# A change to a kernel

A Trainium2 kernel in raw Bass. Each change is traced through the code before it is run; then its result is given, and at the end why.

## The inputs

From the reference program:

~~~python
kernel_name = 'mk_gnn_preln_d1_gnn_r8_6d69e6'
~~~

The reference program's inputs, by name, type and shape:

~~~text
x: float32 [6250, 64]
src: int32 [200000]
dst: int32 [200000]
edge_attr_8: float32 [200000, 8]
L0_gnn_pp_W1: float32 [64, 64]
L0_gnn_pp_b1: float32 [64]
L0_gnn_pp_W2: float32 [64, 64]
L0_gnn_pp_b2: float32 [64]
L0_gnn_pi_W1: float32 [128, 64]
L0_gnn_pi_b1: float32 [64]
L0_gnn_pi_W2: float32 [64, 64]
L0_gnn_pi_b2: float32 [64]
L0_gnn_pi_W3: float32 [64, 512]
L0_gnn_ii_W1: float32 [64, 64]
L0_gnn_ii_b1: float32 [64]
L0_gnn_ii_W2: float32 [64, 64]
L0_gnn_ii_b2: float32 [64]
~~~

## The kernel

This version passes the check below. Parts that the changes do not touch are left out, as marked.

~~~python
from contextlib import ExitStack
import numpy as np
import concourse.bass as bass
from concourse import mybir
def program(nc, x, src, dst, edge_attr, pp_W1, pp_b1, pp_W2, pp_b2, pi_W1, pi_b1, pi_W2, pi_b2, pi_W3,
            ii_W1, ii_b1, ii_W2, ii_b2, out, u_tab, v_tab, loc_tab):
    f32, i32, u32, bf16 = mybir.dt.float32, mybir.dt.int32, mybir.dt.uint32, mybir.dt.bfloat16
    ALU, ACT, AX = mybir.AluOpType, mybir.ActivationFunctionType, mybir.AxisListType
    N, D = x.shape
    E, NB = edge_attr.shape
    P = 128
    EPS = 1e-5
    NPP = 50
    NP = N // NPP
    PAIRS = NPP // 2
    CHUNKS = [(q, min(4, PAIRS - q)) for q in range(0, PAIRS, 4)]
    HALVES = [(q, min(2, PAIRS - q)) for q in range(0, PAIRS, 2)]
    C_STARTS = 6
    HPC = 2
    TILES = 4
    GE = P * TILES
    UN = 4
    NG = -(-E // (GE * UN)) * UN
    ITERS = NG // UN
    FULL = E // GE
    PART = (E - FULL * GE) // TILES
    RB = 4
    RQ = NG // RB
    W = 64
    BW = 512
    NBLK = -(-N // BW)
    F = NB * D
    FC = F // P
    NBT = TILES * NB
    QT = P // TILES
    AHEAD = 2
    NR = 4
    EARLY = 6
    PIECE = -(-FULL // (len(HALVES) + EARLY))
    PIECES = [(lo, min(lo + PIECE, FULL)) for lo in range(0, FULL, PIECE)]
    assert NP * NPP == N and RQ * RB == NG and RQ <= P and PART * TILES + FULL * GE == E and F == FC * P
    assert 3 * NB <= QT and 2 * D == P and 2 * W == P
    ctx = ExitStack()
    with ctx:
        def sb(name, shape, dt=f32):
            return ctx.enter_context(nc.sbuf_tensor(name, shape, dt))
        def sem(name):
            return ctx.enter_context(nc.semaphore(name))
        def sems(name, n):
            return [sem(f"{name}{i}") for i in range(n)]
        x_sb = sb("x_sb", [NP, NPP * D])
        basis = sb("basis", [P, (NG + AHEAD) * NBT])
        src_e = sb("src_e", [P, (NG + UN) * TILES], i32)
        dst_e = sb("dst_e", [P, NG * TILES])
# ... lines 55 to 67 left out
        s_bias = sb("s_bias", [P, 1])
        fast = sb("fast", [1, 1], i32)
        idx_u = sb("idx_u", [P, UN, TILES], i32)
        idx_v = sb("idx_v", [P, TILES], i32)
        u_rows = sb("u_rows", [P, UN, TILES, D])
        v_rows = sb("v_rows", [P, TILES, 3, D], bf16)
        v_win = sb("v_win", [P, UN, 2, D], bf16)
        loc_bc = sb("loc_bc", [P, UN, GE], bf16)
        hot_t = sb("hot_t", [P, 2, GE], bf16)
        hot = sb("hot", [P, UN, TILES, W])
        s_sb = sb("s_sb", [P, TILES, D])
        st_sb = sb("st_sb", [P, 4, GE])
        b_parts = sb("b_parts", [P, UN, TILES, QT], bf16)
        b_rest = sb("b_rest", [P, 2, 2 * NBT])
        bt_sb = sb("bt_sb", [P, 2, P], bf16)
        o_sb = sb("o_sb", [P, 2, FC, GE])
        tt_sb = sb("tt_sb", [P, 2, 2 * P])
        t_sb = sb("t_sb", [P, 2, TILES, D + 1])
# ... lines 86 to 106 left out
        v_rest = tt_sb[0:NP, :, :].rearrange("p r (i d) -> p r i d", d=D)
        rowst = sb("rowst", [RQ, 4, RB])
        span1 = sb("span1", [1, 1])
        base_f = sb("base_f", [1, NG])
        ones1 = sb("ones1", [1, P])
        loc_rows = sb("loc_rows", [RQ, RB, TILES, P], bf16)
        src_rows = sb("src_rows", [RQ, RB, GE])
        dst_rows = sb("dst_rows", [RQ, RB, GE])
        src_raw = src_rows[:, :, :].bitcast(i32)
        dst_raw = dst_rows[:, :, :].bitcast(i32)
        dst_cut = st_sb[0:RQ, :, :]
        node_area = o_sb[0:NP, :, :, :].rearrange("p a c e -> p (a c e)")
        xn = node_area[:, 0:NPP * D].rearrange("p (i d) -> p i d", d=D)
# ... lines 120 to 123 left out
        spread_ps = ctx.enter_context(nc.psum_tensor("spread_ps", [P, TILES, FC * P], f32))
        bank = [spread_ps[:, i, :] for i in range(TILES)] + [
            ctx.enter_context(nc.psum_tensor(f"bank{i}", [P, 512], f32))[:, :] for i in range(TILES, 8)]
        vt_ps = bank[4]
        ut_ps, bt_ps = bank[5][:, 0:2 * P], bank[5][:, 2 * P:3 * P]
        z_ps, t_ps = bank[6][:, 0:2 * P], bank[6][:, 2 * P:2 * P + TILES * D]
        seg_ps = bank[7][0:D + 1, 0:W]
        x_in = sem("x_in")
        weights_in = sem("weights_in")
        padded = sem("padded")
        zeroed = sem("zeroed")
        consts = sem("consts")
        rows_in = sem("rows_in")
        rows_f = sem("rows_f")
        basis_in = sem("basis_in")
        ln = sem("ln")
        sq_done = sem("sq_done")
        normed_v = sem("normed_v")
        prep = sem("prep")
        wprep_pe = sem("wprep_pe")
        wprep_act = sem("wprep_act")
        spread_made = sem("spread_made")
        loc_made = sem("loc_made")
        ht_ps_ready = sem("ht_ps_ready")
        ht_ready = sem("ht_ready")
        a_ps_ready = sem("a_ps_ready")
        a_ready = sem("a_ready")
        uv_ps_ready = sem("uv_ps_ready")
# ... lines 152 to 160 left out
        starts_read = sem("starts_read")
        flag_ready = sem("flag_ready")
        held = sem("held")
        idx_ready = sems("idx_ready", UN)
# ... lines 165 to 204 left out
        stored = sem("stored")
        block = ctx.enter_context(nc.Block())
        def slot(u, lag):
            return (u - lag) % UN
        def count(it, u, lag):
            return it + 2 + (u - lag) // UN
        def dma_count(it, u, lag):
            return it + 1 + (u - lag) // UN
        def has(u, lag, first, last):
            return (not first or u >= lag) and (not last or u < lag)
        N_TAB = [16 * len(HALVES[i::NR]) * 2 for i in range(NR)]
        N_WEIGHT_DMAS = 17
        @block.sync
        def _(sp):
            xv = x.rearrange("(p i) d -> p (i d)", i=NPP)
            sp.dma_start(x_sb[:, :], xv).then_inc(x_in, 16)
            sp.wait_ge(padded, 1)
            for raw, idx in ((dst_raw, dst), (src_raw, src)):
                whole = (RB - 1) * RQ
                sp.dma_start(raw[:, 0:RB - 1, :], idx[0:whole * GE].rearrange(
                    "(b q e) -> q b e", b=RB - 1, e=GE)).then_inc(rows_in, 16)
                sp.dma_start(raw[0:FULL - whole, RB - 1, :], idx[whole * GE:FULL * GE].rearrange(
                    "(q e) -> q e", e=GE)).then_inc(rows_in, 16)
                sp.dma_start(raw[FULL - whole:FULL - whole + 1, RB - 1, 0:E - FULL * GE],
                             idx[FULL * GE:E].rearrange("(q e) -> q e", q=1)).then_inc(rows_in, 16)
            bv = basis[:, :].rearrange("p (g f) -> p g f", f=NBT)
            def load_basis(k):
                lo, hi = PIECES[k]
                sp.dma_start(bv[:, lo:hi, :], edge_attr[lo * GE:hi * GE, :].rearrange(
                    "(g p j) b -> p g (j b)", p=P, j=TILES)).then_inc(basis_in, 16)
            sp.wait_ge(weights_in, 16 * N_WEIGHT_DMAS)
            for k in range(EARLY):
                load_basis(k)
            u_v = u_tab.rearrange("(p i) d -> p i d", i=NPP)
            v_v = v_tab.rearrange("(p i) w d -> p i (w d)", i=NPP)
            for h, (q0, n) in enumerate(HALVES):
                sp.wait_ge(uv_ready, h + 1)
                sp.dma_start(u_v[:, 2 * q0:2 * (q0 + n), :], u_out[:, h % NR, 0:2 * n, :]).then_inc(
                    tables_out[h % NR], 16)
                sp.wait_ge(v_split, h + 1)
                sp.dma_start(v_v[:, 2 * q0:2 * (q0 + n), :],
                             v_parts[:, h % NR, 0:2 * n, :, :].rearrange("p i w d -> p i (w d)")
                             ).then_inc(tables_out[h % NR], 16)
                if EARLY + h < len(PIECES):
                    load_basis(EARLY + h)
                if h == len(HALVES) // 2:
                    sp.wait_ge(loc_made, 1)
                    sp.dma_start(loc_tab.rearrange("(b q) e -> q b e", b=RB),
                                 loc_rows[:, :, :, :].rearrange("q b j p -> q b (j p)")).then_inc(loc_out, 16)
            sp.dma_start(bv[0:PART, FULL, :], edge_attr[FULL * GE:E, :].rearrange(
                "(p j) b -> p (j b)", j=TILES)).then_inc(basis_in, 16)
            for i in range(NR):
                sp.wait_ge(tables_out[i], N_TAB[i])
            sp.wait_ge(loc_out, 16)
            sp.wait_ge(starts_read, 3)
            sp.wait_ge(flag_ready, 1)
            is_fast = sp.value_load(fast[0:1, 0:1], min_val=0, max_val=1)
            def body(it, first, last):
                for u in range(UN):
                    if has(u, 0, first, last):
                        start = sp.value_load(base_row[0:1, bass.ds(it * UN + u, 1)], min_val=0, max_val=N - W)
                        if not first:
                            sp.wait_ge(hot_t_ready[u], count(it, u, UN))
                        sp.dma_start(loc_bc[:, u, :], loc_tab[bass.ds(it * UN + u, 1), :].to_broadcast(
                            [P, GE])).then_inc(loc_in[u], 16)
                        if not first:
                            sp.wait_ge(vt_ready[u], count(it, u, UN))
                        sp.dma_start(v_win[0:W, u, :, :], v_tab[bass.ds(start, W), 0:2, :]).then_inc(v_in[u], 16)
                        sp.dma_start(v_win[W:P, u, 0, :], v_tab[bass.ds(start, W), 2, :]).then_inc(v_in[u], 16)
            with sp.If(is_fast):
                body(0, True, False)
                with sp.Fori(1, ITERS) as it:
                    body(it, False, False)
            ov = out.rearrange("(p i) d -> p (i d)", i=NPP)
            half = 24 * D
            sp.wait_ge(y_ready, 3)
            sp.dma_start(ov[:, 0:half], x_sb[:, 0:half]).then_inc(stored, 16)
            sp.wait_ge(y_ready, 7)
            sp.dma_start(ov[:, half:], x_sb[:, half:]).then_inc(stored, 16)
            sp.wait_ge(stored, 32)
        @block.gpsimd
        def _(pool):
            nc.gpsimd.memset(w1[:], 0.0)
            nc.gpsimd.memset(src_raw[:, RB - 1, :], 0)
            nc.gpsimd.memset(dst_raw[:, RB - 1, :], N)
            nc.gpsimd.memset(basis[:, FULL * NBT:], 0.0)
            pool.drain().then_inc(padded, 1)
            nc.gpsimd.memset(ident[:], 0.0).then_inc(zeroed, 1)
            pool.wait_ge(zeroed, 1)
            nc.gpsimd.affine_select(out=ident[:], in_=ident[:], compare_op=ALU.not_equal, fill=1.0, base=0,
                                    pattern=[[-1, P]], channel_multiplier=1).then_inc(consts, 1)
            nc.gpsimd.memset(ones1[:], 1.0)
            nc.gpsimd.memset(uvw[:], 0.0)
            nc.gpsimd.iota(iota_i[:, 0:1], pattern=[[0, 1]], base=0, channel_multiplier=1)
            pool.drain().then_inc(consts, 1)
            nc.gpsimd.iota(iota_f[:], pattern=[[1, BW]], base=0, channel_multiplier=0,
                           allow_small_or_imprecise_dtypes=True)
            nc.gpsimd.memset(v_win[:], 0.0)
            nc.gpsimd.memset(b_parts[:], 0.0)
            nc.gpsimd.memset(t_sb[:], 1.0)
            nc.gpsimd.memset(src_e[:, NG * TILES:], 0)
            nc.gpsimd.memset(acc[:], 0.0)
            pool.drain().then_inc(consts, 1)
            pool.wait_ge(rows_in, 96)
            nc.gpsimd.tensor_copy(dst_rows[:, :, :], dst_raw).then_inc(rows_f, 1)
            nc.gpsimd.tensor_copy(src_rows[:, :, :], src_raw).then_inc(rows_f, 1)
            pool.wait_ge(prep, 2)
            for b in range(RB):
                nc.gpsimd.tensor_scalar(loc_rows[:, b, :, :], dst_rows[:, b, :].rearrange("q (p j) -> q j p", j=TILES),
                                        rowst[:, 2, b:b + 1], None, ALU.subtract)
            pool.drain().then_inc(loc_made, 1)
            for i in range(NR):
                pool.wait_ge(tables_out[i], N_TAB[i])
            pool.wait_ge(flag_ready, 1)
            is_fast = pool.value_load(fast[0:1, 0:1], min_val=0, max_val=1)
            def body(it, first, last):
                for u in range(UN):
                    if has(u, 0, first, last):
                        pool.wait_ge(idx_ready[u], dma_count(it, u, 0))
                        if not first:
                            pool.wait_ge(ut_ps_ready[u], count(it, u, UN))
                        pool.sem_inc(held, 1)
                        for j in range(TILES):
                            pool.indirect_dma_start(
                                out=u_rows[:, u, j, :], out_offset=None, in_=u_tab[:, :],
                                in_offset=bass.IndirectOffsetOnAxis(ap=idx_u[:, u, j:j + 1].bitcast(u32), axis=0),
                            ).then_inc(u_in[u], 16)
            with pool.If(is_fast):
                body(0, True, False)
                with pool.Fori(1, ITERS) as it:
                    body(it, False, False)
            with pool.Else():
                v_lines = v_tab.rearrange("n w d -> n (w d)")
                with pool.Fori(0, NG) as g:
                    pool.wait_ge(g_idx, g + 1)
                    pool.sem_inc(held, 1)
                    for j in range(TILES):
                        pool.indirect_dma_start(
                            out=u_rows[:, 0, j, :], out_offset=None, in_=u_tab[:, :],
                            in_offset=bass.IndirectOffsetOnAxis(ap=idx_u[:, 0, j:j + 1].bitcast(u32), axis=0),
                        ).then_inc(g_rows, 16)
                        pool.indirect_dma_start(
                            out=v_rows[:, j, :, :].rearrange("p w d -> p (w d)"), out_offset=None, in_=v_lines,
                            in_offset=bass.IndirectOffsetOnAxis(ap=idx_v[:, j:j + 1].bitcast(u32), axis=0),
                        ).then_inc(g_rows, 16)
        @block.scalar
        def _(act):
# ... lines 352 to 376 left out
            def u_v_rows(h):
                n = HALVES[h][1]
                uv = bank[3 + h % 2][0:NP, 0:n * 4 * D].rearrange("p (i w d) -> p i w d", w=2, d=D)
                act.wait_ge(uv_ps_ready, h + 1)
                if h >= NR:
                    act.wait_ge(tables_out[h % NR], 32 * (h // NR))
                nc.scalar.copy(v_parts[:, h % NR, 0:2 * n, 0, :], uv[:, :, 1, :]).then_inc(v_first, 1)
                nc.scalar.copy(u_out[:, h % NR, 0:2 * n, :], uv[:, :, 0, :]).then_inc(uv_ready, 1)
            def v_second(h):
                n = HALVES[h][1]
                act.wait_ge(v_rested, h + 1)
                nc.scalar.copy(v_parts[:, h % NR, 0:2 * n, 2, :], v_rest[:, h % 2, 0:2 * n, :]).then_inc(v_first, 1)
            for c in range(len(CHUNKS) + 2):
                if c < len(CHUNKS):
                    n = CHUNKS[c][1] * NP
                    act.wait_ge(ht_ps_ready, c + 1)
                    if c >= 2:
                        act.wait_ge(a_ps_ready, c - 1)
                    nc.scalar.activation(h_t[:, c % 2, 0:n], bank[c % 2][:, 0:n], ACT.Relu).then_inc(ht_ready, 1)
                if 1 <= c <= len(CHUNKS):
                    k = c - 1
                    n = CHUNKS[k][1] * NP
# ... lines 399 to 402 left out
                    nc.scalar.activation(a_t[:, k % 2, 0:n], bank[(2, 5)[k % 2]][:, 0:n], ACT.Tanh,
                                         bias=b1col[:, 0:1]).then_inc(a_ready, 1)
                if c >= 2:
                    for h in range(HPC * (c - 2), min(HPC * (c - 1), len(HALVES))):
                        u_v_rows(h)
                        if h >= 1:
                            v_second(h - 1)
                    for k in range(2 * (c - 2), min(2 * (c - 1), 2 * TILES)):
                        act.wait_ge(cols_ps, k + 1)
                        dest = (src_gj if k < TILES else dst_gj)[:, :, k % TILES]
                        nc.scalar.copy(dest, bank[6 + k % 2][:, 0:NG]).then_inc(cols_read, 1)
            v_second(len(HALVES) - 1)
            act.wait_ge(consts, 3)
            act.wait_ge(flag_ready, 1)
            is_fast = act.value_load(fast[0:1, 0:1], min_val=0, max_val=1)
            def tanh_z(r):
                return nc.scalar.activation(tt_sb[:, r, :], z_ps, ACT.Tanh, bias=z_bias[:, 0:1])
            def copy_t(r):
                return nc.scalar.copy(t_sb[:, r, :, 0:D].rearrange("p (h q) c -> p q h c", h=2),
                                      t_ps.rearrange("p (q h c) -> p q h c", q=2, h=2))
            def copy_st(dest):
                tiles = dest.rearrange("p (q j e) -> p j q e", q=2, j=2)
                for j in range(2):
                    part = slice(j * D, (j + 1) * D)
                    for h in range(2):
                        last = nc.scalar.activation(tiles[h * D:(h + 1) * D, j], ut_ps[part].rearrange(
                            "p (q e) -> p q e", q=2), ACT.Identity, bias=s_bias[part, 0:1])
                return last
            def body(it, first, last):
                for u in range(UN):
                    if has(u, 0, first, last):
                        act.wait_ge(bt_ps_ready[u], count(it, u, 0))
                        if has(u, 2, first, False):
                            act.wait_ge(spread_ready[slot(u, 2)], count(it, u, 2))
                        nc.scalar.copy(bt_sb[:, u % 2, :], bt_ps).then_inc(bt_ready[u], 1)
                        nc.scalar.copy(idx_u[:, u, :], src_e[:, bass.ds(((it + 1) * UN + u) * TILES, TILES)]
                                       ).then_inc(idx_ready[u], 1)
                        if has(u, 2, first, False):
                            act.wait_ge(s2_ready[slot(u, 2)], count(it, u, 2))
                        copy_st(ut_sb[:, u % 2, :]).then_inc(ut_ready[u], 1)
                    if has(u, 2, first, last):
                        k = slot(u, 2)
                        act.wait_ge(z_ready[k], count(it, u, 2))
                        if has(u, 4, first, False):
                            act.wait_ge(t_ps_ready[slot(u, 4)], count(it, u, 4))
                        tanh_z(k % 2).then_inc(tt_ready[k], 1)
                        act.wait_ge(t_ps_ready[k], count(it, u, 2))
                        if has(u, 4, first, False):
                            act.wait_ge(seg_ready[slot(u, 4)], count(it, u, 4))
                        copy_t(k % 2).then_inc(t_ready[k], 1)
            with act.If(is_fast):
                for k in range(UN):
                    for s in (tt_ready, ut_ready, t_ready, bt_ready):
                        act.sem_inc(s[k], 1)
                body(0, True, False)
                with act.Fori(1, ITERS) as it:
                    body(it, False, False)
                body(ITERS, False, True)
            with act.Else():
                with act.Fori(0, NG) as g:
                    act.wait_ge(g_ps, g + 1)
                    copy_st(s2_sb[:, 0, :])
# ... lines 465 to 471 left out
        def _(dve):
# ... lines 473 to 478 left out
            nc.vector.tensor_tensor(stats[:, 0, :], bn[:, :, 1], bn[:, :, 4], ALU.add)
            nc.vector.tensor_tensor(stats[:, 1, :], bn[:, :, 1], bn[:, :, 4], ALU.subtract)
            nc.vector.tensor_tensor(stats[:, 2, :], bn[:, :, 2], bn[:, :, 5], ALU.add).then_inc(ln, 1)
            dve.wait_ge(ln, 2)
            nc.vector.scalar_tensor_tensor(out=stats[:, 5, :], in0=stats[:, 1, :], scalar=0.25,
                                           in1=stats[:, 1, :], op0=ALU.mult, op1=ALU.mult)
            nc.vector.tensor_scalar(stats[:, 2, :], stats[:, 2, :], 1.0 / D, EPS, ALU.mult, ALU.add)
            nc.vector.tensor_scalar(stats[:, 0, :], stats[:, 0, :], 0.5, None, ALU.mult).then_inc(ln, 1)
            dve.wait_ge(ln, 3)
            nc.vector.tensor_tensor(stats[:, 3, :], stats[:, 2, :], stats[:, 5, :], ALU.add).then_inc(ln, 2)
            dve.wait_ge(consts, 2)
            nc.vector.tensor_copy(ident_b[:], ident[:])
            nc.vector.tensor_scalar(iota_i[:, 1:2], iota_i[:, 0:1], W - 1, None, ALU.bitwise_and)
            nc.vector.tensor_scalar(iota_i[:, 0:1], iota_i[:, 0:1], NB - 1, None, ALU.bitwise_and).then_inc(ln, 1)
            dve.wait_ge(ln, 6)
            nc.vector.tensor_copy(iota_p[:], iota_i[:, 1:2])
# ... lines 495 to 498 left out
            for c, (q0, n) in enumerate(CHUNKS):
                for i in range(2 * q0, 2 * (q0 + n)):
                    last = nc.vector.tensor_scalar(xn[:, i, :], x3[:, i, :], stats[:, 0, i:i + 1],
                                                   stats[:, 5, i:i + 1], ALU.subtract, ALU.mult)
                last.then_inc(normed_v, 1)
            dve.wait_ge(ln, 7)
            dve.wait_ge(consts, 3)
            nc.vector.tensor_scalar(spread[:], iota_f[:, 0:NB].unsqueeze(2).to_broadcast([P, NB, D]),
                                    iota_8[:, 0:1], None, ALU.is_equal).then_inc(spread_made, 1)
            def split_v(halves):
                for h in halves:
                    n = HALVES[h][1]
                    uv = bank[3 + h % 2][0:NP, 0:n * 4 * D].rearrange("p (i w d) -> p i w d", w=2, d=D)
                    r, parts = v_rest[:, h % 2, 0:2 * n, :], v_parts[:, h % NR, 0:2 * n]
                    dve.wait_ge(v_first, 2 * h + 1)
                    dve.wait_ge(uv_ready, h + 1)
                    if h >= 2:
                        dve.wait_ge(v_split, h - 1)
                    nc.vector.tensor_tensor(r, uv[:, :, 1, :], parts[:, :, 0, :], ALU.subtract).then_inc(v_rested, 1)
            def finish_v(halves):
                for h in halves:
                    n = HALVES[h][1]
                    r, parts = v_rest[:, h % 2, 0:2 * n, :], v_parts[:, h % NR, 0:2 * n]
                    dve.wait_ge(v_first, min(2 * h + 3, 2 * len(HALVES)))
                    nc.vector.tensor_tensor(parts[:, :, 1, :], r, parts[:, :, 2, :], ALU.subtract).then_inc(v_split, 1)
            dve.wait_ge(rows_f, 1)
            nc.vector.tensor_reduce(out=rowst[:, 0, :], in_=dst_rows[:], axis=AX.X, op=ALU.min).then_inc(prep, 1)
            dve.wait_ge(prep, 1)
            nc.vector.tensor_scalar(rowst[:, 2, :], rowst[:, 0, :], float(N - W), None, ALU.min).then_inc(prep, 1)
            nc.vector.scalar_tensor_tensor(out=dst_cut, in0=dst_rows[:], scalar=float(N), in1=dst_rows[:],
                                           op0=ALU.is_lt, op1=ALU.mult).then_inc(prep, 1)
            dve.wait_ge(prep, 3)
            nc.vector.tensor_reduce(out=rowst[:, 1, :], in_=dst_cut, axis=AX.X, op=ALU.max).then_inc(prep, 1)
            dve.wait_ge(prep, 4)
            nc.vector.tensor_tensor(rowst[:, 3, :], rowst[:, 1, :], rowst[:, 2, :], ALU.subtract).then_inc(prep, 1)
            def windows():
                dve.wait_ge(starts_ps, 1)
                nc.vector.tensor_reduce(out=span1[:, 0:1], in_=bank[6][0:1, 0:NG], axis=AX.X,
                                        op=ALU.max).then_inc(starts_read, 1)
                nc.vector.tensor_copy(base_f[:], bank[7][0:1, 0:NG]).then_inc(starts_read, 1)
                dve.wait_ge(starts_read, 1)
                nc.vector.tensor_scalar(fast[:], span1[:, 0:1], float(W), None, ALU.is_lt).then_inc(flag_ready, 1)
                nc.vector.tensor_copy(base_row[:], bank[7][0:1, 0:NG]).then_inc(starts_read, 1)
            for h in range(len(HALVES)):
                split_v([h])
                if h >= 1:
                    finish_v([h - 1])
                if h == HPC * (C_STARTS - 1) - 1:
                    windows()
            finish_v([len(HALVES) - 1])
            dve.wait_ge(cols_read, 2 * TILES)
            dve.wait_ge(starts_ps, 2)
            nc.vector.tensor_tensor(loc_e[:, :].rearrange("p (g j) -> p g j", j=TILES), dst_gj,
                                    bank[6][:, 0:NG].unsqueeze(2).to_broadcast([P, NG, TILES]),
                                    ALU.subtract).then_inc(starts_read, 1)
            dve.wait_ge(starts_read, 4)
            dve.wait_ge(consts, 3)
            dve.wait_ge(flag_ready, 1)
            is_fast = dve.value_load(fast[0:1, 0:1], min_val=0, max_val=1)
            def products(r):
                return nc.vector.tensor_tensor(
                    o_sb[:, r, :, :].rearrange("p c (j e) -> p j c e", j=TILES),
                    s2_sb[:, r, :].rearrange("p (j e) -> p j e", j=TILES).unsqueeze(2).to_broadcast(
                        [P, TILES, FC, P]),
                    spread_ps[:, :, :].rearrange("p j (c e) -> p j c e", c=FC), ALU.mult)
            def split_views(s):
                return b_parts[:, s:s + 2, :, :], b_rest[:, s // 2, :].rearrange("p (s t b) -> p s t b", s=2, b=NB)
            def split_values(n):
                return basis[:, bass.ds(n * NBT, 2 * NBT)].rearrange("p (s t b) -> p s t b", s=2, b=NB)
            def split_first(n, s, used):
                parts, _ = split_views(s)
                if used is not None:
                    dve.wait_ge(bt_ps_ready[s + 1], used)
                nc.vector.tensor_copy(parts[:, :, :, 0:NB], split_values(n)).then_inc(part1[s], 1)
            def split_rest(n, s, made):
                parts, left = split_views(s)
                dve.wait_ge(part1[s], made)
                nc.vector.tensor_tensor(left, split_values(n), parts[:, :, :, 0:NB], ALU.subtract
                                        ).then_inc(rest[s], 1)
            def split_second(s, made):
                parts, left = split_views(s)
                dve.wait_ge(rest[s], made)
                nc.vector.tensor_copy(parts[:, :, :, NB:2 * NB], left).then_inc(part2[s], 1)
            def split_third(s, made):
                parts, left = split_views(s)
                dve.wait_ge(part2[s], made)
                nc.vector.tensor_tensor(parts[:, :, :, 2 * NB:3 * NB], left, parts[:, :, :, NB:2 * NB],
                                        ALU.subtract).then_inc(part3[s], 1)
            def body(it, first, last):
                for u in range(UN):
                    n = it * UN + u
                    if has(u, 4, first, last):
                        k = slot(u, 4)
                        start = dve.value_load(base_row[0:1, bass.ds(n - UN, 1)], min_val=0, max_val=N - W)
                        window = acc[:, bass.ds(start, W)]
                        if has(u, 5, first, False):
                            dve.wait_ge(acc_done[slot(u, 5)], count(it, u, 5))
                        dve.wait_ge(seg_ready[k], count(it, u, 4))
                        nc.vector.tensor_tensor(window, window, seg_ps, ALU.add).then_inc(acc_done[k], 1)
                    split = u % 2 == 1 and has(u, 0, first, last)
                    if split:
                        split_first(n + 1, (u + 1) % UN,
                                    None if first and u + 2 < UN else count(it, u + 2, UN))
                    if has(u, 1, first, last):
                        k = slot(u, 1)
                        dve.wait_ge(ut_ready[k], count(it, u, 1))
                        dve.wait_ge(vt_ready[k], count(it, u, 1))
                        if has(u, 3, first, False):
                            dve.wait_ge(o_ready[slot(u, 3)], count(it, u, 3))
                        nc.vector.tensor_tensor(s2_sb[:, k % 2, :], ut_sb[:, k % 2, :], vt_ps,
                                                ALU.add).then_inc(s2_ready[k], 1)
                    if split:
                        split_rest(n + 1, (u + 1) % UN, count(it, u + 1, 0))
                    if has(u, 0, first, last):
                        dve.wait_ge(loc_in[u], 16 * dma_count(it, u, 0))
                        if has(u, 2, first, False):
                            dve.wait_ge(vt_ready[slot(u, 2)], count(it, u, 2))
                        nc.vector.tensor_scalar(hot_t[:, u % 2, :], loc_bc[:, u, :], iota_p[:, 0:1], None,
                                                ALU.is_equal).then_inc(hot_t_ready[u], 1)
                    if split:
                        split_second((u + 1) % UN, count(it, u + 1, 0))
                    if has(u, 2, first, last):
                        k = slot(u, 2)
                        if has(u, 6, first, False):
                            dve.wait_ge(seg_ready[k], count(it, u, 6))
                        nc.vector.tensor_tensor(
                            hot[:, k, :, :],
                            loc_e[:, bass.ds((n - 2) * TILES, TILES)].unsqueeze(2).to_broadcast([P, TILES, W]),
                            iota_f[:, 0:W].unsqueeze(1).to_broadcast([P, TILES, W]),
                            ALU.is_equal).then_inc(hot_ready[k], 1)
                    if split:
                        split_third((u + 1) % UN, count(it, u + 1, 0))
                    if has(u, 1, first, last):
                        k = slot(u, 1)
                        dve.wait_ge(s2_ready[k], count(it, u, 1))
                        if has(u, 3, first, False):
                            dve.wait_ge(z_ready[slot(u, 3)], count(it, u, 3))
                        dve.wait_ge(spread_ready[k], count(it, u, 1))
                        products(k % 2).then_inc(o_ready[k], 1)
            with dve.If(is_fast):
                for k in range(UN):
                    for s in (hot_t_ready, hot_ready, s2_ready, part1, rest, part2, part3, o_ready, acc_done):
                        dve.sem_inc(s[k], 1)
                for k in range(UN):
                    nc.vector.tensor_copy(idx_u[:, k, :], src_e[:, k * TILES:(k + 1) * TILES]
                                          ).then_inc(idx_ready[k], 1)
                dve.wait_ge(basis_in, 16 * (len(PIECES) + 1))
                split_first(0, 0, None)
                split_rest(0, 0, 2)
                split_second(0, 2)
                split_third(0, 2)
                body(0, True, False)
                with dve.Fori(1, ITERS) as it:
                    body(it, False, False)
                body(ITERS, False, True)
                for k in range(UN):
                    dve.wait_ge(acc_done[k], ITERS + 1)
            with dve.Else():
                dve.wait_ge(basis_in, 16 * (len(PIECES) + 1))
                dve.sem_inc(g_seg, 1)
                with dve.Fori(0, NG) as g:
                    nc.vector.tensor_copy(idx_u[:, 0, :], src_e[:, bass.ds(g * TILES, TILES)])
                    nc.vector.tensor_copy(idx_v[:], dst_e[:, bass.ds(g * TILES, TILES)])
                    nc.vector.tensor_copy(dcur[:], dst_e[:, bass.ds(g * TILES, TILES)])
                    values = basis[:, bass.ds(g * NBT, NBT)].rearrange("p (t b) -> p t b", b=NB)
                    parts = b_parts[:, 0, :, :]
                    left = b_rest[:, 0, 0:NBT].rearrange("p (t b) -> p t b", b=NB)
                    nc.vector.tensor_copy(parts[:, :, 0:NB], values)
                    dve.drain()
                    nc.vector.tensor_scalar(idx_v[:], idx_v[:], float(N - 1), None, ALU.min).then_inc(g_idx, 1)
                    nc.vector.tensor_tensor(left, values, parts[:, :, 0:NB], ALU.subtract)
                    dve.drain()
                    nc.vector.tensor_copy(parts[:, :, NB:2 * NB], left)
                    dve.drain()
                    nc.vector.tensor_tensor(parts[:, :, 2 * NB:3 * NB], left, parts[:, :, NB:2 * NB],
                                            ALU.subtract).then_inc(g_parts, 1)
                    dve.wait_ge(g_rows, (g + 1) * (2 * TILES * 16))
                    nc.vector.tensor_tensor(s_sb[:], u_rows[:, 0], v_rows[:, :, 0, :], ALU.add)
# ... lines 677 to 683 left out
                    dve.sem_inc(held, 1)
                    with dve.Fori(0, NBLK) as blk:
                        dve.wait_ge(g_seg, g * NBLK + blk + 1)
                        for j in range(TILES):
                            last = nc.vector.tensor_scalar(hot_blk[:, j, :], iota_f[:], dcur[:, j:j + 1], None,
                                                           ALU.is_equal)
                        last.then_inc(g_hot, 1)
                        dve.drain()
                        nc.vector.tensor_scalar(dcur[:], dcur[:], -float(BW), None, ALU.add)
                        dve.wait_ge(g_seg, g * NBLK + blk + 2)
                        nc.vector.tensor_tensor(acc[:, bass.ds(blk * BW, BW)], acc[:, bass.ds(blk * BW, BW)],
# ... lines 695 to 697 left out
            for c in range(7):
                n = min(8, NPP - 8 * c) * D
                dve.wait_ge(y_ps, c + 1)
                nc.vector.tensor_tensor(x_sb[:, c * 512:c * 512 + n], x_sb[:, c * 512:c * 512 + n],
                                        bank[c][0:NP, 0:n], ALU.add).then_inc(y_ready, 1)
        @block.tensor
        def _(pe):
            TWICE = (slice(0, D), slice(D, P))
            pe.wait_ge(consts, 2)
            pe.wait_ge(weights_in, 16 * N_WEIGHT_DMAS)
            for k in range(3):
# ... lines 709 to 731 left out
            def columns(k):
                rows = src_rows if k < TILES else dst_rows
                pe.wait_ge(rows_f, 2)
                if k >= 2:
                    pe.wait_ge(cols_read, k - 1)
                for b in range(RB):
                    last = nc.tensor.transpose(
                        bank[6 + k % 2][:, b * RQ:(b + 1) * RQ],
                        rows[:, b, :].rearrange("q (p j) -> q j p", j=TILES)[:, k % TILES, :], ident[0:RQ, 0:RQ])
                last.then_inc(cols_ps, 1)
            def starts():
                pe.wait_ge(prep, 5)
                pe.wait_ge(cols_read, 2 * TILES)
                for b in range(RB):
                    for r, k in ((3, 6), (2, 7)):
                        last = nc.tensor.transpose(bank[k][0:1, b * RQ:(b + 1) * RQ], rowst[:, r, b:b + 1],
                                                   ident[0:RQ, 0:RQ])
                last.then_inc(starts_ps, 1)
            for c in range(len(CHUNKS) + 2):
                if c < len(CHUNKS):
                    q0, n = CHUNKS[c]
                    pe.wait_ge(normed_v, c + 1)
# ... lines 754 to 760 left out
                    last.then_inc(ht_ps_ready, 1)
                if 1 <= c <= len(CHUNKS):
                    k = c - 1
                    n = CHUNKS[k][1] * NP
# ... lines 765 to 769 left out
                if c >= 2:
                    k = c - 2
                    pe.wait_ge(a_ready, k + 1)
                    pe.wait_ge(wprep_act, 3)
                    for h in range(HPC * k, min(HPC * (k + 1), len(HALVES))):
                        q0, n = HALVES[h]
                        if h >= 2:
                            pe.wait_ge(uv_ready, h - 1)
# ... lines 778 to 783 left out
                        last.then_inc(uv_ps_ready, 1)
                    for k in range(2 * (c - 2), min(2 * (c - 1), 2 * TILES)):
                        columns(k)
                    if c == C_STARTS:
# ... lines 788 to 793 left out
            pe.wait_ge(spread_made, 1)
            pe.wait_ge(uv_ready, len(HALVES))
            pe.wait_ge(v_split, len(HALVES))
            pe.wait_ge(consts, 3)
            pe.wait_ge(flag_ready, 1)
            is_fast = pe.value_load(fast[0:1, 0:1], min_val=0, max_val=1)
            def transpose_rows(rows):
                for q in range(2):
                    last = nc.tensor.transpose(ut_ps[:, q * P:(q + 1) * P],
                                               rows[:, 2 * q:2 * q + 2, :].rearrange("p j k -> p (j k)"), ident[:])
                return last
            def transpose_parts(k):
                return nc.tensor.matmul(bt_ps, b_parts[:, k, :, :].rearrange("p t q -> p (t q)"), ident_b[:],
                                        start=True, stop=True)
            def spread_basis(r):
                for c in range(FC):
                    for j in range(TILES):
                        q = slice(QT * j, QT * j + 3 * NB)
                        last = nc.tensor.matmul(spread_ps[:, j, c * P:(c + 1) * P],
                                                spread[q, 2 * c:2 * c + 2, :].rearrange("p b k -> p (b k)"),
                                                bt_sb[q, r, :], start=True, stop=True)
                return last
            def z_group(r):
                for c in range(FC):
                    for h in range(2):
                        last = nc.tensor.matmul(z_ps[h * D:(h + 1) * D, 0:2 * P], g_sb[:, c, :],
                                                o_sb[:, r, c, 2 * h * P:(2 * h + 2) * P],
                                                start=(c == 0), stop=(c == FC - 1))
                return last
            def t_transposes(r):
                for q in range(2):
                    last = nc.tensor.transpose(t_ps[:, q * P:(q + 1) * P], tt_sb[:, r, q * P:(q + 1) * P], ident[:])
                return last
            def body(it, first, last_pass):
                for u in range(UN):
                    if has(u, 0, first, last_pass):
                        pe.wait_ge(u_in[u], 64 * dma_count(it, u, 0))
                        if has(u, 1, first, False):
                            pe.wait_ge(ut_ready[slot(u, 1)], count(it, u, 1))
                        transpose_rows(u_rows[:, u]).then_inc(ut_ps_ready[u], 1)
                        pe.wait_ge(part3[u - u % 2], count(it, u, 0))
                        transpose_parts(u).then_inc(bt_ps_ready[u], 1)
                    if has(u, 1, first, last_pass):
                        k = slot(u, 1)
                        pe.wait_ge(bt_ready[k], count(it, u, 1))
                        if has(u, 2, first, False):
                            pe.wait_ge(o_ready[slot(u, 2)], count(it, u, 2))
                        spread_basis(k % 2).then_inc(spread_ready[k], 1)
                    if has(u, 2, first, last_pass):
                        k = slot(u, 2)
                        pe.wait_ge(o_ready[k], count(it, u, 2))
                        if has(u, 3, first, False):
                            pe.wait_ge(t_ready[slot(u, 3)], count(it, u, 3))
                        z_group(k % 2).then_inc(z_ready[k], 1)
                    if has(u, 0, first, last_pass):
                        pe.wait_ge(v_in[u], 32 * dma_count(it, u, 0))
                        if has(u, 1, first, False):
                            pe.wait_ge(s2_ready[slot(u, 1)], count(it, u, 1))
                        pe.wait_ge(hot_t_ready[u], count(it, u, 0))
                        for w in range(2):
                            for half in TWICE:
                                last = nc.tensor.matmul(vt_ps[half, :], v_win[:, u, w, :], hot_t[:, u % 2, :],
                                                        start=(w == 0), stop=(w == 1))
                        last.then_inc(vt_ready[u], 1)
                    if has(u, 3, first, last_pass):
                        k = slot(u, 3)
                        pe.wait_ge(t_ready[k], count(it, u, 3))
                        pe.wait_ge(hot_ready[k], count(it, u, 3))
                        if has(u, 4, first, False):
                            pe.wait_ge(acc_done[slot(u, 4)], count(it, u, 4))
                        for j in range(TILES):
                            last = nc.tensor.matmul(seg_ps, t_sb[:, k % 2, j, :], hot[:, k, j, :],
                                                    start=(j == 0), stop=(j == TILES - 1))
                        last.then_inc(seg_ready[k], 1)
                    if has(u, 2, first, last_pass):
                        k = slot(u, 2)
                        pe.wait_ge(tt_ready[k], count(it, u, 2))
                        t_transposes(k % 2).then_inc(t_ps_ready[k], 1)
# ... lines 872 to 906 left out
NAMES = ["x", "src", "dst", "edge_attr_8"] + ["L0_gnn_" + n for n in (
    "pp_W1", "pp_b1", "pp_W2", "pp_b2", "pi_W1", "pi_b1", "pi_W2", "pi_b2", "pi_W3", "ii_W1", "ii_b1", "ii_W2",
    "ii_b2")]
def kernel(**inputs):
# ... lines 911 to 914 left out
    aps = [nc.dram_tensor(n, arrays[n].shape, mybir.dt.from_np(arrays[n].dtype), kind="ExternalInput").ap()
# ... lines 916 to 918 left out
    out = nc.dram_tensor("out", (n_nodes, d), f32, kind="ExternalOutput").ap()
    u_tab = nc.dram_tensor("u_tab", (n_nodes, d), f32).ap()
    v_tab = nc.dram_tensor("v_tab", (n_nodes, 3, d), mybir.dt.bfloat16).ap()
    loc_tab = nc.dram_tensor("loc_tab", (392, 512), mybir.dt.bfloat16).ap()
# ... lines 923 to 926 left out
~~~

## The check

Each version is built for the chip and then run in the instruction-level simulator with its race detector on. The run must end, and the outputs must be finite and agree with the reference within bounds. A version can fail by a data race, a semaphore race, a deadlock, NaN or inf, wrong values, a read of memory that it has not written, or a refusal by the build. The simulator fills memory that was never written with NaN and refuses most reads of bytes that still belong to an earlier tile.

## Change 1, to the kernel above

~~~diff
--- before.py
+++ after.py
@@ -35,10 +35,12 @@
     QT = P // TILES
     AHEAD = 2
     NR = 4
-    EARLY = 6
-    PIECE = -(-FULL // (len(HALVES) + EARLY))
+    EARLY, LATE, NEED = 6, 5, 4
+    HALF_PIECES = 6
+    PIECE = -(-FULL // (EARLY + HALF_PIECES + LATE))
     PIECES = [(lo, min(lo + PIECE, FULL)) for lo in range(0, FULL, PIECE)]
     assert NP * NPP == N and RQ * RB == NG and RQ <= P and PART * TILES + FULL * GE == E and F == FC * P
+    assert (EARLY + HALF_PIECES) * PIECE >= UN * NEED + AHEAD and len(PIECES) > EARLY + HALF_PIECES
     assert 3 * NB <= QT and 2 * D == P and 2 * W == P
     ctx = ExitStack()
     with ctx:
@@ -245,20 +247,23 @@
                 sp.dma_start(v_v[:, 2 * q0:2 * (q0 + n), :],
                              v_parts[:, h % NR, 0:2 * n, :, :].rearrange("p i w d -> p i (w d)")
                              ).then_inc(tables_out[h % NR], 16)
-                if EARLY + h < len(PIECES):
+                if h < HALF_PIECES:
                     load_basis(EARLY + h)
                 if h == len(HALVES) // 2:
                     sp.wait_ge(loc_made, 1)
                     sp.dma_start(loc_tab.rearrange("(b q) e -> q b e", b=RB),
                                  loc_rows[:, :, :, :].rearrange("q b j p -> q b (j p)")).then_inc(loc_out, 16)
-            sp.dma_start(bv[0:PART, FULL, :], edge_attr[FULL * GE:E, :].rearrange(
-                "(p j) b -> p (j b)", j=TILES)).then_inc(basis_in, 16)
+            sp.wait_ge(flag_ready, 1)
+            is_fast = sp.value_load(fast[0:1, 0:1], min_val=0, max_val=1)
+            sp.wait_ge(starts_read, 3)
+            def load_basis_rest():
+                for k in range(EARLY + HALF_PIECES, len(PIECES)):
+                    load_basis(k)
+                sp.dma_start(bv[0:PART, FULL, :], edge_attr[FULL * GE:E, :].rearrange(
+                    "(p j) b -> p (j b)", j=TILES)).then_inc(basis_in, 16)
             for i in range(NR):
                 sp.wait_ge(tables_out[i], N_TAB[i])
             sp.wait_ge(loc_out, 16)
-            sp.wait_ge(starts_read, 3)
-            sp.wait_ge(flag_ready, 1)
-            is_fast = sp.value_load(fast[0:1, 0:1], min_val=0, max_val=1)
             def body(it, first, last):
                 for u in range(UN):
                     if has(u, 0, first, last):
@@ -273,8 +278,11 @@
                         sp.dma_start(v_win[W:P, u, 0, :], v_tab[bass.ds(start, W), 2, :]).then_inc(v_in[u], 16)
             with sp.If(is_fast):
                 body(0, True, False)
+                load_basis_rest()
                 with sp.Fori(1, ITERS) as it:
                     body(it, False, False)
+            with sp.Else():
+                load_basis_rest()
             ov = out.rearrange("(p i) d -> p (i d)", i=NPP)
             half = 24 * D
             sp.wait_ge(y_ready, 3)
@@ -313,10 +321,10 @@
                 nc.gpsimd.tensor_scalar(loc_rows[:, b, :, :], dst_rows[:, b, :].rearrange("q (p j) -> q j p", j=TILES),
                                         rowst[:, 2, b:b + 1], None, ALU.subtract)
             pool.drain().then_inc(loc_made, 1)
+            pool.wait_ge(flag_ready, 1)
+            is_fast = pool.value_load(fast[0:1, 0:1], min_val=0, max_val=1)
             for i in range(NR):
                 pool.wait_ge(tables_out[i], N_TAB[i])
-            pool.wait_ge(flag_ready, 1)
-            is_fast = pool.value_load(fast[0:1, 0:1], min_val=0, max_val=1)
             def body(it, first, last):
                 for u in range(UN):
                     if has(u, 0, first, last):
@@ -412,7 +420,6 @@
                         dest = (src_gj if k < TILES else dst_gj)[:, :, k % TILES]
                         nc.scalar.copy(dest, bank[6 + k % 2][:, 0:NG]).then_inc(cols_read, 1)
             v_second(len(HALVES) - 1)
-            act.wait_ge(consts, 3)
             act.wait_ge(flag_ready, 1)
             is_fast = act.value_load(fast[0:1, 0:1], min_val=0, max_val=1)
             def tanh_z(r):
@@ -521,16 +528,24 @@
                     r, parts = v_rest[:, h % 2, 0:2 * n, :], v_parts[:, h % NR, 0:2 * n]
                     dve.wait_ge(v_first, min(2 * h + 3, 2 * len(HALVES)))
                     nc.vector.tensor_tensor(parts[:, :, 1, :], r, parts[:, :, 2, :], ALU.subtract).then_inc(v_split, 1)
-            dve.wait_ge(rows_f, 1)
-            nc.vector.tensor_reduce(out=rowst[:, 0, :], in_=dst_rows[:], axis=AX.X, op=ALU.min).then_inc(prep, 1)
-            dve.wait_ge(prep, 1)
-            nc.vector.tensor_scalar(rowst[:, 2, :], rowst[:, 0, :], float(N - W), None, ALU.min).then_inc(prep, 1)
-            nc.vector.scalar_tensor_tensor(out=dst_cut, in0=dst_rows[:], scalar=float(N), in1=dst_rows[:],
-                                           op0=ALU.is_lt, op1=ALU.mult).then_inc(prep, 1)
-            dve.wait_ge(prep, 3)
-            nc.vector.tensor_reduce(out=rowst[:, 1, :], in_=dst_cut, axis=AX.X, op=ALU.max).then_inc(prep, 1)
-            dve.wait_ge(prep, 4)
-            nc.vector.tensor_tensor(rowst[:, 3, :], rowst[:, 1, :], rowst[:, 2, :], ALU.subtract).then_inc(prep, 1)
+            def rows_step(step):
+                if step == 0:
+                    dve.wait_ge(rows_f, 1)
+                    nc.vector.tensor_reduce(out=rowst[:, 0, :], in_=dst_rows[:], axis=AX.X,
+                                            op=ALU.min).then_inc(prep, 1)
+                elif step == 1:
+                    dve.wait_ge(prep, 1)
+                    nc.vector.tensor_scalar(rowst[:, 2, :], rowst[:, 0, :], float(N - W), None,
+                                            ALU.min).then_inc(prep, 1)
+                    nc.vector.scalar_tensor_tensor(out=dst_cut, in0=dst_rows[:], scalar=float(N), in1=dst_rows[:],
+                                                   op0=ALU.is_lt, op1=ALU.mult).then_inc(prep, 1)
+                elif step == 2:
+                    dve.wait_ge(prep, 3)
+                    nc.vector.tensor_reduce(out=rowst[:, 1, :], in_=dst_cut, axis=AX.X,
+                                            op=ALU.max).then_inc(prep, 1)
+                    dve.wait_ge(prep, 4)
+                    nc.vector.tensor_tensor(rowst[:, 3, :], rowst[:, 1, :], rowst[:, 2, :],
+                                            ALU.subtract).then_inc(prep, 1)
             def windows():
                 dve.wait_ge(starts_ps, 1)
                 nc.vector.tensor_reduce(out=span1[:, 0:1], in_=bank[6][0:1, 0:NG], axis=AX.X,
@@ -539,12 +554,17 @@
                 dve.wait_ge(starts_read, 1)
                 nc.vector.tensor_scalar(fast[:], span1[:, 0:1], float(W), None, ALU.is_lt).then_inc(flag_ready, 1)
                 nc.vector.tensor_copy(base_row[:], bank[7][0:1, 0:NG]).then_inc(starts_read, 1)
+            rows_step(0)
             for h in range(len(HALVES)):
                 split_v([h])
                 if h >= 1:
                     finish_v([h - 1])
+                if h % 2 == 1:
+                    rows_step((h + 1) // 2)
                 if h == HPC * (C_STARTS - 1) - 1:
                     windows()
+                    dve.wait_ge(flag_ready, 1)
+                    is_fast = dve.value_load(fast[0:1, 0:1], min_val=0, max_val=1)
             finish_v([len(HALVES) - 1])
             dve.wait_ge(cols_read, 2 * TILES)
             dve.wait_ge(starts_ps, 2)
@@ -552,9 +572,6 @@
                                     bank[6][:, 0:NG].unsqueeze(2).to_broadcast([P, NG, TILES]),
                                     ALU.subtract).then_inc(starts_read, 1)
             dve.wait_ge(starts_read, 4)
-            dve.wait_ge(consts, 3)
-            dve.wait_ge(flag_ready, 1)
-            is_fast = dve.value_load(fast[0:1, 0:1], min_val=0, max_val=1)
             def products(r):
                 return nc.vector.tensor_tensor(
                     o_sb[:, r, :, :].rearrange("p c (j e) -> p j c e", j=TILES),
@@ -642,13 +659,16 @@
                 for k in range(UN):
                     nc.vector.tensor_copy(idx_u[:, k, :], src_e[:, k * TILES:(k + 1) * TILES]
                                           ).then_inc(idx_ready[k], 1)
-                dve.wait_ge(basis_in, 16 * (len(PIECES) + 1))
+                dve.wait_ge(basis_in, 16 * (EARLY + HALF_PIECES))
                 split_first(0, 0, None)
                 split_rest(0, 0, 2)
                 split_second(0, 2)
                 split_third(0, 2)
                 body(0, True, False)
-                with dve.Fori(1, ITERS) as it:
+                with dve.Fori(1, NEED) as it:
+                    body(it, False, False)
+                dve.wait_ge(basis_in, 16 * (len(PIECES) + 1))
+                with dve.Fori(NEED, ITERS) as it:
                     body(it, False, False)
                 body(ITERS, False, True)
                 for k in range(UN):
~~~

### Trace

1. The hunks, in order.
- Constants: `EARLY, LATE, NEED = 6, 5, 4`, `HALF_PIECES = 6`, a new `PIECE`, a new assert. They touch the ranges of `basis` that each DMA fills.
- SP half loop: `load_basis` only for `h < 6`. The remaining pieces and the tail move into `load_basis_rest()`. `flag_ready`, the load of `fast` and `starts_read` move ahead of the `tables_out` waits.
- SP branches: `load_basis_rest()` after `body(0, True, False)`, and in a new `Else`. Semaphore `basis_in`.
- Pool: `flag_ready` and the value load move ahead of `tables_out`.
- Scalar: `act.wait_ge(consts, 3)` removed.
- Vector: the row statistics become `rows_step(0..2)`, spread over h. They touch `rowst`, `dst_cut` (a view of `st_sb`) and `prep`.
- Vector: `flag_ready` and the load of `fast` move after `windows()`. The second `consts, 3` wait is removed.
- Vector fast path: the first `basis_in` wait becomes `16 * (EARLY + HALF_PIECES)`, the `Fori` is split at `NEED`, and the full wait sits between the two loops.

2. Sizes. `loc_tab` has 392 rows of 512, so NG = 392, RQ = 98, ITERS = 98. NG is rounded up to 4 groups, so E lies in (198656, 200704] and FULL is between 388 and 392. There are 25 pairs, hence 13 HALVES and 7 CHUNKS. `NAMES` suggests NB = 8, so NBT = 32. `PIECE` = ceil(FULL/17) = 23 or 24, and PIECES has 17 entries (16*23 = 368 < FULL, and 17*23 = 391; with 392, 24 gives 17). Twelve pieces cover 276 groups or more. The assert asks for 4*4 + 2 = 18 and 17 > 12, so both parts hold.

3. Does DVE read basis beyond the first twelve pieces before the full wait? In the body, `split_first(n + 1, ...)` runs at odd u and reads two groups. At it = 0, u = 1 it reads groups 2, 3; at it = 3, u = 3, n = 15, it reads 16, 17. Those are below 18, and so below 276. The second loop starts at it = 4 after the wait for 16*18 = 288. At it = 97, u = 3 it reads 392, 393, which `memset(basis[:, FULL * NBT:], 0.0)` covers. The split of `Fori` keeps every trip: 1..3 and 4..97. By index the reads are right.

4. Do the totals still meet? On the fast path SP issues 6 + 6 + 5 pieces plus the tail = 18 DMAs, total 288. On the slow path `Else` issues the same number, and DVE waits 288 there. SP issues the rest with no wait on anything that DVE does behind its `basis_in` waits, so nothing starves.

5. The first wait is new in kind: `dve.wait_ge(basis_in, 16 * (EARLY + HALF_PIECES))`, value 192, on a semaphore that can reach 288. Which increments can bring it to 192? The intended ones are pieces 0..11, issued before and in the half loop. Pieces 12..16 and the tail increment the same `basis_in`.
   Is the issue of pieces 12..16 ordered after the DVE wait, or after completion of pieces 0..11? SP before them waits on `flag_ready`, `starts_read`, `tables_out` and `loc_out`. None of these is raised by a basis DMA. `flag_ready` is raised in `windows()`, before the DVE wait in program order.

6. `body(0, True, False)` on SP stands between. With `first` True, both `if not first` waits are skipped (`hot_t_ready`, `vt_ready`), so it only loads `base_row` and issues 12 DMAs. SP therefore reaches `load_basis(12)` without any word from DVE's fast path. DVE before the 192 wait does idx copies and `sem_inc`s; SP waits on none of those.

7. Does queue order save it? All these DMAs leave SP. The Trainium skill's DMA page says that completion is not FIFO per issuing engine, that increments come from up to 16 engines finishing independently, and that two in-flight DMAs sharing a semaphore let a wait for the first pass on the second's early completions. Thus 192 can be made from, say, 11 full pieces, part of piece 11 and part of piece 12. The wait can be met by different increments, and the increments of pieces 12..16 have no order with it. The previous wait was for the whole total, so no such mixing was possible. For the reads behind this wait (groups 0, 1, and so on up to 17, all in piece 0) the same gap removes the proof that piece 0 has landed. Piece 0 was issued long before, so real corruption is improbable, but the ordering is not established.

8. Do other partial waits on DMA semaphores share the form? `tables_out[h % NR]` is waited at 32*(h // NR) by the scalar engine before it produces the rows whose DMAs raise it further, so the later increments follow the wait. `loc_in[u]` is reissued only after `hot_t_ready[u]`. The new wait has no such gate.

9. Removed `consts, 3` on the scalar engine: `copy_t` writes `t_sb` and `src_e` padding is read; both are memset by Pool. DVE waits `consts, 3` ahead of `spread`, then raises `flag_ready` in `windows()`, which the scalar engine waits for. The order survives through that chain. DVE itself keeps the earlier `consts` wait.

10. `rows_step`: step 0 before the loop, steps 1 and 2 at h = 1 and 3; step 3 and later match no branch. `prep` still goes 1, 2, 3, 4, 5 in the same order. Pool's `wait_ge(prep, 2)` is met after h = 1. PE's `starts()` at c = 6 needs 5, given after h = 3; DVE reaches h = 3 on PE's chunk c = 3. SP waits `loc_made` at h = 6, and Pool needs only h = 1. No cycle. `dst_cut` is written while the main loop, the user of `st_sb` in the shown code, has not started; some alias lines are left out.

11. Early flag loads: `windows()` runs at h = 2*5 - 1 = 9. SP's `flag_ready` wait follows its 13 halves, and DVE's h = 10..12 need nothing from SP beyond `tables_out`, which SP issues in its loop beforehand. Pool's wait follows `loc_made`. On DVE, the load follows `wait_ge(flag_ready, 1)`, so `fast` is written by then. SP's `starts_read, 3` precedes `base_row` loads. These close.

12. Weighing. Index ranges, totals, constants and the moved row steps hold. One fault stands: the 192 wait on `basis_in`, with unordered increments from pieces 12 to 16 on the fast path. It depends on the fast branch being taken, which the window test decides from the data and which the kernel is built around. A detector that tracks which increments may meet a wait is expected to report it, and no value error is expected ahead of it. The forecast is a semaphore race.

Verdict before the run: it fails with a semaphore race (chance of passing: 14 in 100).

### Result

The version failed with a semaphore race.

~~~text
SemaphoreRace: SP (I-225) increments semaphore 107:basis_in from 192 to 208 and is not ordered after DVE (I-1237)'s wait for it >= 192, which can be met by SP (I-61) (incremented it to 16), SP (I-62) (incremented it to 32), SP (I-63) (incremented it to 48), SP (I-64) (incremented it to 64), SP (I-65) (incremented it to 80), SP (I-66) (incremented it to 96), SP (I-71) (incremented it to 112), SP (I-76) (incremented it to 128), SP (I-81) (incremented it to 144), SP (I-86) (incremented it to 160), SP (I-91) (incremented it to 176), SP (I-96) (incremented it to 192) and also by SP (I-62) (incremented it to 32), SP (I-63) (incremented it to 48), SP (I-64) (incremented it to 64), SP (I-65) (incremented it to 80), SP (I-66) (incremented it to 96), SP (I-71) (incremented it to 112), SP (I-76) (incremented it to 128), SP (I-81) (incremented it to 144), SP (I-86) (incremented it to 160), SP (I-91)
~~~

## Trying a fix

Steps 5 to 7 found it: I-225, taking basis_in from 192 to 208, is the first late piece; I-1237 is DVE's 192 wait. The printed message is cut. A repair can order late increments after the twelve counted ones; an SP wait at their issue serves both branches.

~~~diff
--- before.py
+++ after.py
@@ -258,4 +258,5 @@
             sp.wait_ge(starts_read, 3)
             def load_basis_rest():
+                sp.wait_ge(basis_in, 16 * (EARLY + HALF_PIECES))
                 for k in range(EARLY + HALF_PIECES, len(PIECES)):
                     load_basis(k)
~~~

Only twelve basis DMAs precede SP's new wait, so 192 means all of them landed, and every later increment follows the counted ones. That makes DVE's wait safe even without a signal from DVE. The twelve were issued earlier without needing the late pieces, so no cycle appears, and the total stays 288. The remaining risk is a fault in the moved waits or row steps that this race hid. Chance of passing: 88 in 100.

The patched version passed the check.

The run confirms the repair under the check; it was not run on a chip. The patch cures the fault: late increments now follow the twelve that DVE's wait counts. It gives up overlap: SP holds the late pieces, and on the fast path the window loads of its `Fori`, until those twelve land. The rest of change 1 stays. The moved row steps and flag loads passed with the patch; no run tested them alone.

## Why change 1 failed

For a wait for at least a count, an uncounted increment is safe when it is ordered after the wait, or after the increments that the wait counted; it races when it is ordered after neither and the wait can also be met with it in place of a counted one. The message reports the missing order, and the DMA page of the Trainium skill gives the hardware side that step 7 retells. Before the change, DVE waited only for the whole total of that version, 16 × 20 = 320 for 19 pieces and the tail, so no later increment existed.

Harm on a chip is unclear: between this wait and the full wait DVE reads only groups 0 to 17, all in piece 0, and whether the `tables_out` waits prove that piece landed depends on how many DMA engines they use.

The trace in hindsight. The forecast of a semaphore race was right, and steps 5 to 7 decided it.

Step 10 has one false phrase: it calls the main loop "the user of `st_sb` in the shown code". The printed code names `st_sb` only in its declaration and in `dst_cut`; any main-loop alias is in left-out lines. Step 10 also rested on a left-out call for `starts()` at c = 6. Step 6's "SP waits on none of those" holds only up to `load_basis(12)`: in its `Fori`, SP later waits for `hot_t_ready`, which is among the semaphores that those `sem_inc`s raise.

Step 8 sought a gate on DVE's wait. The patched version shows the other way: SP waits for the counted increments themselves. It keeps the moved row steps, flag loads and removed `consts` waits, so they were no fault under the check.

To carry over. When a wait for at least a count stops below the semaphore's final total, check that every increment that it does not count is ordered after the wait or after the increments that it counts; otherwise make the issuer of the later increments wait for that count first, or give those increments their own semaphore and wait for each total.
